# A change to a kernel

A Trainium2 kernel in raw Bass. Each change is traced through the code before it is run; then its result is given, and at the end why.

## The inputs

The reference program's inputs, by name, type and shape:

~~~text
x: float32 [16, 112, 256]
ctx_1024: float32 [16, 375, 256]
mask_Bx1xS2_ik1: int32 [16, 1, 375]
L0_xattn_Wq: float32 [256, 256]
L0_xattn_bq: float32 [256]
L0_xattn_Wk: float32 [256, 256]
L0_xattn_bk: float32 [256]
L0_xattn_Wv: float32 [256, 256]
L0_xattn_bv: float32 [256]
L0_xattn_Wo: float32 [256, 256]
L0_xattn_bo: float32 [256]
L0_xattn_g0: float32 [256]
L0_xattn_beta0: float32 [256]
L0_ffn_gate_w: float32 [256, 8]
L0_ffn_gate_b: float32 [8]
L0_ffn_rw1: float32 [8, 256, 512]
L0_ffn_rb1: float32 [8, 512]
L0_ffn_rw2: float32 [8, 256, 512]
L0_ffn_rb2: float32 [8, 512]
L0_ffn_rw3: float32 [8, 512, 256]
L0_ffn_rb3: float32 [8, 256]
L0_ffn_sw1: float32 [2, 256, 512]
L0_ffn_sb1: float32 [2, 512]
L0_ffn_sw2: float32 [2, 256, 512]
L0_ffn_sb2: float32 [2, 512]
L0_ffn_sw3: float32 [2, 512, 256]
L0_ffn_sb3: float32 [2, 256]
L1_xattn_Wq: float32 [256, 256]
L1_xattn_Wk: float32 [256, 256]
L1_xattn_Wv: float32 [256, 256]
L1_xattn_Wo: float32 [256, 256]
L1_ffn_W: float32 [256, 256]
L1_ffn_b: float32 [256]
L1_ffn_V_r: float32 [256, 32]
L1_ffn_C: float32 [256, 32]
~~~

## The kernel

This version passes the check below. Parts that the changes do not touch are left out, as marked.

~~~python
from contextlib import ExitStack
import concourse.bass as bass
from concourse import mybir
F32 = mybir.dt.float32
BF16 = mybir.dt.bfloat16
I32 = mybir.dt.int32
ALU = mybir.AluOpType
AX_X = mybir.AxisListType.X
ACT = mybir.ActivationFunctionType
P = 128
B, S, D = 16, 112, 256
K = 375
KC = 125
NKC = K // KC
KP = (NKC - 1) * KC + P
C = D // P
G = 4
NG = B // G
GS = G * S
E, SE, H = 8, 2, 512
HM = H // P
NH, HD = 16, 16
NT_E = B * S // P
REGION = B * S + P
ROWS = E * REGION + E * P
# ... lines 26 to 31 stand in the diff
TWO_MINUS_ONES = -1.0 - 0xBF80 / 2.0 ** 23
class Count:
    def __init__(self, turn=0, per=0, base=0):
        self.turn, self.per, self.base, self.n = turn, per, base, 0
    def __call__(self, n=1):
        self.n += n
        return self.now()
    def now(self):
        return self.turn * self.per + (self.base + self.n)
def wait_alone(eng, always, semaphore, value):
    value = eng.to_reg(value)
    eng.wait_ge(always, 1)
    eng.wait_ge(semaphore, value)
def first_layer(nc, ctx, stages, then, dram, x_res, xh_moe, weight1, weight2, slots, expert_row, row_base, weights, mhalf, ps, bank, ident, ones, tiles_ready, scattered, new_semaphore, pool_semaphore, block):
    def sb(name, shape, dt=F32):
        return ctx.enter_context(nc.sbuf_tensor(name, shape, dt))
# ... lines 48 to 50 left out
    (ctxT, ctxn, mask_i, drop, keep, sc, scm, probs, pT, uT, qT, xhT, xh), (wk1, wv1, cT, ka, kr, va), (sw1, sw2, sw3, gluT) = stages
    add = drop
    GE = G * E
    given = gluT[:].rearrange("p m t -> p (m t)")
# ... lines 55 to 57 left out
    cols = sb("cols", [P, 3, C])
    bqk = sb("bqk", [P, C])
# ... lines 60 to 66 stand in the diff
    gw = sb("gw", [P, C, E])
    gb = sb("gb", [S, E])
    sb12 = sb("sb12", [P, 2, SE * HM])
    sb3_b = sb("sb3_b", [S, SE, D])
# ... lines 71 to 79 left out
    rsum = sb("rsum", [S, G])
    rrec = sb("rrec", [S, G])
# ... lines 82 to 87 stand in the diff
    steps = sb("steps", [S, NT_E])
    tiles = sb("tiles", [S, NTILE])
# ... lines 90 to 100 left out
    both = sb("both", [S, G, E])
# ... lines 102 to 104 left out
    places = sb("places", [S, 2, B], I32)
    counts = sb("counts", [S, NG, E])
# ... lines 107 to 113 stand in the diff
    started = sb("started", [S, NTILE, SEG])
    begun = sb("begun", [S, NTILE])
# ... lines 116 to 122 left out
    behind, within = (started[:].rearrange("p t e -> p (t e)")[:, k * B * NTILE:(k + 1) * B * NTILE].rearrange("p (b t) -> p b t", b=B) for k in range(2))
# ... lines 124 to 127 left out
    s = {n: sem(n) for n in (
        "qk_in", "bias_in", "vo_in", "ident_in", "x_in0", "x_in1", "x_in2", "x_in3", "small_in", "wk1_in", "wv1_in", "shared_in", "route_in",
        "ctx_in0", "ctx_in1", "ctx_in2", "ctx_in3", "cT_in0", "cT_in1", "cT_in2", "k_out0", "k_out1", "v_out0", "v_out1",
# ... lines 131 to 137 stand in the diff
    NORMS = {("x", 0): 0, ("x", 1): 1, ("a", 0): 2, ("h", 0): 3, ("x", 2): 4, ("a", 1): 5, ("h", 1): 6, ("x", 3): 7,
             ("a", 2): 8, ("h", 2): 9, ("a", 3): 10, ("h", 3): 11}
    TURNS = {("x", 0): 0, ("x", 1): 1, ("h", 0): 2, ("x", 2): 3, ("h", 1): 4, ("x", 3): 5, ("h", 2): 6, ("h", 3): 7}
    U = SE * HM
    def up_in(i, m):
        if i == NG - 1:
            return (0, 1) if m % 2 else (4, 5)
# ... lines 145 to 150 stand in the diff
    experts, second = then(s)
    @block.sync
    def _(sp):
        def load_inputs(i):
            sp.dma_start(x_res[:, i * G:(i + 1) * G, :], dram["x"][i * G:(i + 1) * G].rearrange("b s d -> s b d")).then_inc(s[f"x_in{i}"], 16)
# ... lines 156 to 190 left out
        for dst, name in ((g0_b, "g0"), (beta_b, "beta0")):
            sp.dma_start(dst[:], dram[name].rearrange("(o n) -> o n", o=1).to_broadcast([S, D])).then_inc(s["small_in"], 16)
# ... lines 193 to 206 left out
        for dst, name in ((before, "before"), (iota, "iota"), (lower, "lower"), (steps, "steps"), (tiles, "tiles"), (region, "region"), (partition, "partition")):
# ... lines 208 to 243 left out
    def _(pool):
# ... lines 245 to 260 left out
        def power(what, i):
            pool.wait_ge(s["mv_ready"], NORMS[what, i] + 1)
            of, to = (mv_x, rstd_x) if what == "x" else (mv, rstd)
# ... lines 264 to 266 left out
        def add_bias(i):
            pool.wait_ge(s["sb3_ready"], 2)
            pool.wait_ge(s["xh1_ready"], (i + 1) * G)
            pool.tensor_tensor(x_res[:, i * G:(i + 1) * G, :], x_res[:, i * G:(i + 1) * G, :],
                               sb3_b[:, 0, :].unsqueeze(1).to_broadcast([S, G, D]), ALU.add).then_inc(s["sb3_added"], 1)
        pool.memset(ones[:], 1.0).then_inc(s["ones_ready"], 1)
        pool.memset(mhalf[:], -0.5).then_inc(s["pool"], 1)
        pool.wait_ge(s["x_in0"], 16)
# ... lines 275 to 287 left out
        pool.tensor_scalar(sb3_b[:, 0, :], sb3_b[:, 0, :], 1.0 / SE, None, ALU.mult).then_inc(s["sb3_ready"], 1)
# ... lines 289 to 294 left out
        for i in range(NG):
# ... lines 296 to 309 left out
            power("a", i)
            if i + 1 == NG:
# ... lines 312 to 318 stand in the diff
        for j in range(G):
            pool.wait_ge(s["p12_ps"], (NG - 1) * U + j + 1)
# ... lines 321 to 323 left out
        for e in range(E):
            if e % 2 == 0:
                pool.wait_ge(s["p12_ps"], (NG - 1) * U + G + e // 2 + 1)
            pool.indirect_dma_start(out=dram["xg"], out_offset=bass.IndirectOffsetOnAxis(ap=pads[:, e:e + 1], axis=0),
# ... lines 328 to 331 left out
    def _(v):
        V, done = nc.vector, s["dve"]
        n = Count()
        stat_at = [0] * G
        def mean_var(what, i, src):
            to = mv_x if what == "x" else mv
# ... lines 338 to 340 left out
            for j in range(G):
                v.wait_ge(done, n.now() - (G - 1 - j))
                if j < G - 1:
                    V.bn_aggr(to[:, j, :], stat[:, j, :])
                else:
                    V.bn_aggr(to[:, j, :], stat[:, j, :]).then_inc(s["mv_ready"], 1)
        def normalized(what, i, dst, sign):
# ... lines 348 to 350 left out
            for j in range(G):
                V.tensor_scalar(dst(j), x_res[:, i * G + j, :], of[:, j, 0:1], by[:, j:j + 1],
                                ALU.subtract, ALU.mult).then_inc(sign, 1)
# ... lines 354 to 365 left out
        def scores(b):
# ... lines 367 to 378 left out
            V.tensor_scalar(nmx[:, j:j + 1], mx[:, j:j + 1], -1.0, None, ALU.mult).then_inc(s["max_ready"], 1)
# ... lines 380 to 384 left out
        def o_out(b):
# ... lines 386 to 390 left out
            V.scalar_tensor_tensor(o_sb[:, j, :], bank[7][0:S, D:2 * D], rrec[:, j:j + 1], bo_b[:],
                                   ALU.mult, ALU.add).then_inc(s["o_read"], 1)
# ... lines 393 to 403 left out
        def centred(i):
            v.wait_ge(s["mv_ready"], NORMS["a", i] + 1)
            for j in range(G):
                V.scalar_tensor_tensor(o_sb[:, j, :], o_sb[:, j, :], mv[:, j, 0:1], g0_b[:], ALU.subtract, ALU.mult).then_inc(done, 1)
                n()
        def scaled(i, at):
            v.wait_ge(s["rstd_ready"], NORMS["a", i] + 1)
            v.wait_ge(s["beta_added"], i + 1)
            for j in range(G):
                v.wait_ge(done, at - (G - 1 - j))
                V.scalar_tensor_tensor(x_res[:, i * G + j, :], o_sb[:, j, :], rstd[:, j:j + 1], x_res[:, i * G + j, :],
                                       ALU.mult, ALU.add).then_inc(done, 1)
                n()
        def hidden_stats(i):
            v.wait_ge(done, n.now())
# ... lines 419 to 435 stand in the diff
            v.wait_ge(s["k1_ready"], b + 1)
            V.tensor_tensor(kr[:], ps[:, 2:4, 0:KP], ka[:, b % 2, 0, :, :], ALU.subtract).then_inc(s["k_read"], 1)
# ... lines 438 to 442 left out
        def keys(b):
            keys_read(b)
            keys_parted(b)
# ... lines 446 to 449 left out
        def gates_below_top(i):
            v.wait_ge(s["l_ps"], i + 1)
            V.tensor_tensor(logits[:], bank[7][0:S, 0:GE].rearrange("p (g e) -> p g e", g=G), over_tokens(gb[:]), ALU.add).then_inc(s["l_read"], 1)
            v.wait_ge(s["l_read"], i + 1)
            V.tensor_reduce(top[:], logits[:], axis=AX_X, op=ALU.max).then_inc(done, 1)
            v.wait_ge(done, n())
            V.tensor_tensor(gates[:], logits[:], wide(top[:]), ALU.subtract).then_inc(s["sub_ready"], 1)
        def gates_weighted(i):
            v.wait_ge(s["exp_ready"], i + 1)
            V.tensor_reduce(top[:], gates[:], axis=AX_X, op=ALU.add).then_inc(done, 1)
# ... lines 460 to 462 left out
            V.tensor_tensor(gates[:], gates[:], wide(top[:]), ALU.mult).then_inc(done, 1)
            n()
        def chosen(i, weight, one):
            weight, one = weight[:, i * G:(i + 1) * G], one[:, i * G:(i + 1) * G, :]
            v.wait_ge(done, n.now())
            V.tensor_reduce(weight, gates[:], axis=AX_X, op=ALU.max).then_inc(done, 1)
# ... lines 469 to 471 left out
            V.tensor_scalar(hit[:], hit[:], -float(E), float(E), ALU.mult, ALU.add).then_inc(done, 1)
# ... lines 473 to 475 left out
            V.tensor_reduce(index[:], cand[:], axis=AX_X, op=ALU.min).then_inc(done, 1)
# ... lines 477 to 479 left out
        def first_out(i):
            v.wait_ge(done, n.now())
            V.scalar_tensor_tensor(gates[:].rearrange("p b e -> p (b e)"), one1[:, i * G:(i + 1) * G, :].rearrange("p b e -> p (b e)"), -2.0,
                                   gates[:].rearrange("p b e -> p (b e)"), ALU.mult, ALU.add).then_inc(done, 1)
            n()
        def both_chosen(i):
            v.wait_ge(done, n.now())
            V.tensor_tensor(both[:], one1[:, i * G:(i + 1) * G, :], one2[:, i * G:(i + 1) * G, :], ALU.add).then_inc(s["both_ready"], 1)
        def slotted(i):
# ... lines 489 to 500 left out
            for k, one in enumerate((one1, one2)):
                V.tensor_tensor(cand[:], one[:, group, :], slot[:], ALU.mult).then_inc(done, 1)
                v.wait_ge(done, n())
                V.tensor_reduce(slot_f[:, k, group], cand[:], axis=AX_X, op=ALU.add).then_inc(done, 1)
# ... lines 505 to 512 left out
        def tiles_counted():
            V.memset(upto[:, 0, :], 0.0).then_inc(done, 1)
            v.wait_ge(done, n())
            V.tensor_tensor(over[:], counts[:].rearrange("p g e -> p (g e)").unsqueeze(2).to_broadcast([S, SEG, NT_E]),
                            steps[:].unsqueeze(1).to_broadcast([S, SEG, NT_E]), ALU.is_gt).then_inc(done, 1)
            v.wait_ge(done, n())
            V.tensor_reduce(upto[:, 1:, :].rearrange("p g e -> p (g e)"), over[:], axis=AX_X, op=ALU.add).then_inc(done, 1)
            v.wait_ge(done, n())
            V.tensor_tensor(ntile[:], upto[:, 1:, :], upto[:, 0:NG, :], ALU.subtract).then_inc(done, 1)
# ... lines 522 to 531 stand in the diff
            V.tensor_copy(first[:, SEG:], before_g[:, NG:]).then_inc(done, 1)
            n()
            n()
        def segments_begun():
            v.wait_ge(done, n.now())
            V.tensor_tensor(started[:], tiles[:].unsqueeze(2).to_broadcast([S, NTILE, SEG]),
                            first[:, 1:].unsqueeze(1).to_broadcast([S, NTILE, SEG]), ALU.is_ge).then_inc(done, 1)
            v.wait_ge(done, n())
            V.tensor_reduce(begun[:], started[:], axis=AX_X, op=ALU.add).then_inc(done, 1)
            n()
        def experts_of_tiles():
            V.tensor_reduce(wraps[:], started[:, :, E - 1::E], axis=AX_X, op=ALU.add).then_inc(done, 1)
            n()
            V.scalar_tensor_tensor(row_of[:], upto[:, 0:NG, :], float(P), region[0:S, :].unsqueeze(1).to_broadcast([S, NG, E]),
                                   ALU.mult, ALU.add).then_inc(done, 1)
            v.wait_ge(done, n())
            V.scalar_tensor_tensor(expert_f[:], wraps[:], -float(E), begun[:], ALU.mult, ALU.add).then_inc(done, 1)
            V.scalar_tensor_tensor(at_first[:, 0:SEG], first[:, 0:SEG], -float(P), row_of[:].rearrange("p g e -> p (g e)"),
                                   ALU.mult, ALU.add).then_inc(done, 1)
            V.tensor_scalar(at_first[:, SEG:], first[:, SEG:], -float(P), float(E * REGION), ALU.mult, ALU.add).then_inc(done, 1)
# ... lines 552 to 556 left out
        def rows_of_tiles():
            v.wait_ge(done, n.now())
            V.tensor_tensor(started[:], started[:], jump[:].unsqueeze(1).to_broadcast([S, NTILE, SEG]), ALU.mult).then_inc(done, 1)
            v.wait_ge(done, n())
            V.tensor_reduce(base_f[:], started[:], axis=AX_X, op=ALU.add).then_inc(done, 1)
            n()
        def moves_of_tiles():
            v.wait_ge(done, n.now())
            V.scalar_tensor_tensor(base_f[:], tiles[:], float(P), base_f[:], ALU.mult, ALU.add).then_inc(done, 1)
            v.wait_ge(done, n())
            V.tensor_copy(row_base[:], base_f[0:1, :]).then_inc(tiles_ready, 1)
            V.scalar_tensor_tensor(shift[:], tiles[:], float(P), base_f[:], ALU.mult, ALU.subtract).then_inc(done, 1)
            n()
        def tiles_behind(k):
            v.wait_ge(done, n.now())
# ... lines 572 to 608 left out
        v.wait_ge(s["fold_ps"], 4)
# ... lines 610 to 641 left out
        for i in range(1, NG):
# ... lines 643 to 646 left out
            scores(b + 2)
            scores(b + 3)
# ... lines 649 to 657 stand in the diff
                keys_parted(b)
            elif i == NG - 1:
                keys_parted(b - 1)
            glu(i - 1, 1)
# ... lines 662 to 684 left out
            at = n.now()
            glu(i - 1, 6)
            scaled(i, at)
# ... lines 688 to 690 left out
            glu(i - 1, 7)
            if i > 1:
                keys_parted(b)
# ... lines 694 to 705 stand in the diff
                    keys_parted(b + 3)
        i = NG - 1
        shared_out(i - 1, 0)
        keys(13)
        shared_out(i - 1, 1)
# ... lines 711 to 714 left out
        chosen(i, weight2, one2)
        both_chosen(i)
# ... lines 717 to 726 stand in the diff
        experts_of_tiles()
        glu(i, 2)
        rows_of_tiles()
        glu(i, 3)
        moves_of_tiles()
        tiles_behind(0)
        glu(i, 4)
        slots_of_outputs(0)
        glu(i, 5)
        tiles_behind(1)
        glu(i, 6)
        slots_of_outputs(1)
# ... lines 739 to 752 stand in the diff
                a.wait_ge(s["T_ps"], TURNS[what, i] * C + (c + 1))
                A(dst[:, c, :], bank[6 + c][:, 0:GS], ACT.Copy).then_inc(s["T_ready"], 1)
        def queries(i):
            for m in range(C):
                a.wait_ge(s["q_ps"], i * C + (m + 1))
                A(qT[:, m, :], bank[4 + m][:, 0:GS], ACT.Identity, bias=bqk[:, m:m + 1]).then_inc(s["q_ready"], 1)
        def exps(b):
            j = b % G
            a.wait_ge(s["max_ready"], b + 1)
            A(probs[:, b % 2, :], scm[:, b % 2, :], ACT.Exp, bias=nmx[:, j:j + 1], accum_out=rsum[:, j:j + 1]).then_inc(s["p_ready"], 1)
        def p_out(b):
# ... lines 764 to 766 left out
            A(pT[:, b % 2, :], bank[6][0:KC, 0:NKC * S], ACT.Copy).then_inc(s["pT_ready"], 1)
        def silus(i, m):
            if i == 0 and m == 0:
                a.wait_ge(s["small_in"], 16 * 6)
            a.wait_ge(s["p12_ps"], i * U + (m + 1))
            if i or m >= 2:
                a.wait_ge(s["glu_ready"], i * U + (m - 1))
            A(silu[:, m % 2, :], bank[up_in(i, m)[0]][:, 0:GS], ACT.Silu, bias=sb12[:, 0, m:m + 1]).then_inc(s["silu_ready"], 1)
        def keys(b):
            a.wait_ge(s["k_ps"], b + 1)
            if b >= 2:
                a.wait_ge(s[f"k_out{b % 2}"], b // 2 * 16)
            A(ka[:, b % 2, 0, :, :], ps[:, 2:4, 0:KP], ACT.Copy).then_inc(s["k1_ready"], 1)
        def values(b):
            a.wait_ge(s["v_ps"], b + 1)
            if b >= 2:
                a.wait_ge(s[f"v_out{b % 2}"], b // 2 * 16)
            lo, hi = values_in(b)
            A(va[0:KC, b % 2, 0:2, :, 0:HD], bank[lo][0:KC, :].rearrange("p (c h d) -> p c h d", c=2, d=HD), ACT.Copy)
            A(va[0:KC, b % 2, 2, :, 0:HD], bank[hi][0:KC, 0:D].rearrange("p (h d) -> p h d", d=HD), ACT.Copy).then_inc(s["v_ready"], 1)
        turned_over("x", 0, xhT)
        a.wait_ge(s["folded"], 3)
        queries(0)
        exps(0)
        exps(1)
# ... lines 792 to 795 left out
        keys(0)
# ... lines 797 to 808 left out
        def gates_up(i):
            a.wait_ge(s["sub_ready"], i + 1)
            A(gates[:], gates[:], ACT.Exp).then_inc(s["exp_ready"], 1)
        for i in range(1, NG):
# ... lines 813 to 829 left out
            for m in range(4, U - 1):
                silus(i - 1, m)
            if i > 1:
                keys(b)
            else:
                values(b)
            silus(i - 1, U - 1)
            if i > 1 and b < NV:
# ... lines 838 to 849 stand in the diff
                    values(b + 3)
                else:
# ... lines 852 to 865 stand in the diff
        mm = nc.tensor.matmul
        def turn_over(what, i, src):
# ... lines 868 to 900 left out
        def gated(i):
# ... lines 902 to 906 left out
            last.then_inc(s["l_ps"], 1)
# ... lines 908 to 922 left out
        def o(b):
            t.wait_ge(s["uT_ready"], b + 1)
            for c in range(C):
                last = mm(bank[7][0:S, D:2 * D], uT[:, b % 2, c * S:(c + 1) * S], wvo[:, c, :], start=c == 0, stop=c == C - 1)
            last.then_inc(s["o_ps"], 1)
        def up(i, m, halves=range(2)):
            if m == 0 and 0 in halves:
                t.wait_ge(s["shared_in"], 48)
# ... lines 931 to 937 stand in the diff
                if i < NG - 1:
# ... lines 939 to 945 stand in the diff
            for k in halves:
                for c in range(C):
                    last = mm(bank[up_in(i, m)[k]][:, 0:GS], (sw1, sw2)[k][:, e, c, h * P:(h + 1) * P], x1T[:, c, :], start=c == 0, stop=c == C - 1)
            if 1 in halves:
                last.then_inc(s["p12_ps"], 1)
        def down(i, j, blocks=range(U)):
            b = i * G + j
            if 0 in blocks:
# ... lines 954 to 965 stand in the diff
            return ctxT[:, b, :, :] if b < G else cT[:, (b - G) % 3, :, :]
        def keys(b, halves=range(C)):
            if 0 in halves:
                if b < G:
                    t.wait_ge(s[f"ctx_in{b}"], 48)
                else:
                    t.wait_ge(s[f"cT_in{(b - G) % 3}"], ((b - G) // 3 + 1) * 16)
                t.wait_ge(s["k_read"], b)
                if b > G:
                    t.wait_ge(s["v_ready"], min(b, NV))
            for m in halves:
                for c in range(C):
                    last = mm(ps[:, 2 + m, 0:KP], wk1[:, c, m * P:(m + 1) * P], context_T(b)[:, c, :], start=c == 0, stop=c == C - 1)
            if C - 1 in halves:
                last.then_inc(s["k_ps"], 1)
        def values(b, chunks=range(NKC)):
            if 0 in chunks:
                if b < G:
                    t.wait_ge(s["v_ready"], b)
                else:
                    t.wait_ge(s["k_read"], b + 1)
            for k in chunks:
                for c in range(C):
                    last = mm(bank[values_in(b)[k // 2]][0:KC, (k % 2) * D:(k % 2 + 1) * D], context_T(b)[:, c, k * KC:(k + 1) * KC],
                              wv1[:, c, :], start=c == 0, stop=c == C - 1)
            if NKC - 1 in chunks:
                last.then_inc(s["v_ps"], 1)
        def positions(i):
# ... lines 994 to 996 left out
            mm(bank[6][:, GE:2 * GE], ones[0:S, :], row, start=True, stop=True).then_inc(s["pos_ps"], 1)
# ... lines 998 to 1001 left out
        last.then_inc(s["fold_ps"], 1)
# ... lines 1003 to 1006 left out
        last.then_inc(s["fold_ps"], 1)
        t.wait_ge(s["ident_in"], 16)
        inputs_over(0)
        t.wait_ge(s["bias_in"], 32)
# ... lines 1011 to 1014 left out
        for k in range(C):
            mm(bank[5][0:S, GS + C:GS + C + 1], rep[:, 0, k, :], cols[:, 0, k:k + 1], start=k == 0, stop=k == C - 1)
        for k in range(C):
            last = mm(bank[5][0:S, 0:D], rep[:, 0, k, :], wq_t[:, k, :], start=k == 0, stop=k == C - 1)
        last.then_inc(s["fold_ps"], 1)
        inputs_in(0)
        scores(0)
# ... lines 1022 to 1028 stand in the diff
        p_T(1)
        scores(3)
# ... lines 1031 to 1033 left out
        keys(0)
        t.wait_ge(s["wv1_in"], 16)
        values(0)
# ... lines 1037 to 1054 left out
        for i in range(1, NG):
# ... lines 1056 to 1063 left out
            t.wait_ge(s["l_read"], i)
# ... lines 1065 to 1085 left out
            t.wait_ge(s["glu_ready"], (i - 1) * U + 6)
            if i > 1:
                keys(b)
            else:
                values(b)
            up(i - 1, 7)
            if i > 1 and b < NV:
                values(b)
                down(i - 1, 0, range(U // 2))
                keys(b + 1)
                down(i - 1, 0, range(U // 2, U))
            else:
# ... lines 1098 to 1113 stand in the diff
                    values(b + 3)
                else:
                    inputs_in(i + 1)
                    keys(b + 3)
# ... lines 1118 to 1121 left out
        down(i - 1, 1)
        gated(i)
        keys(14, (0,))
# ... lines 1125 to 1131 stand in the diff
            up(i, m)
        for j in range(G - 1):
            down(i, j)
        experts["tensor_ahead"](t, 0)
        down(i, G - 1, range(U // 2))
        experts["tensor_ahead"](t, 1)
        down(i, G - 1, range(U // 2, U))
        t.wait_ge(s["k_read"], B)
# ... lines 1140 to 1146 stand in the diff
        return new_semaphore(name)
    rw1, rw2, rw3 = weights
    h1, h2, rows, rowsT, rb12, rb3, y, w12 = tensors
    s = {n: sem("c_" + n) for n in (
        "rows_in0", "rows_in1", "rT_ps", "rT_ready", "p1_ps", "p2_ps", "h1_ready", "silu_ready", "h2_ready",
        "glu_ready", "y_ps", "y_ready", "bias_in0", "bias_in1", "w1_ready", "w2_ready")}
# ... lines 1153 to 1155 left out
    LAST = NTILE - 1
    def y_bank(n):
        return bank[6 - n % 2]
    def sync(sp):
        sp.wait_ge(tiles_ready, 2)
        sp.wait_ge(scattered, 16 * (2 * B + E))
        def load_last_bias(n, e):
            if n >= 2:
                sp.wait_ge(s["y_ready"], n - 1)
            sp.dma_start(rb3[:, n % 2, :], dram["rb3"][bass.ds(e, 1), :].to_broadcast([P, D])).then_inc(s[f"rb3_in{n % 2}"], 16)
        behind = None
        for n in range(NTILE):
            q = n % 2
            at = sp.value_load(row_base[0:1, n:n + 1], min_val=0, max_val=ROWS - P)
            if n >= 2:
                sp.wait_ge(s["rT_ps"], n - 1)
            sp.dma_start(rows[:, q, :], xg[bass.ds(at, P), :]).then_inc(s[f"rows_in{q}"], 16)
# ... lines 1173 to 1175 left out
            sp.dma_start(rb12[:, q, :], dram["rb12"][bass.ds(e, 1), :].rearrange("o (p x) -> (o p) x", p=P)).then_inc(s[f"bias_in{q}"], 16)
            if n:
                load_last_bias(n - 1, behind)
            behind = e
# ... lines 1180 to 1188 left out
        V = nc.vector
# ... lines 1190 to 1204 left out
            V.tensor_tensor(h2[:, q, :], h1[:, q, :], h2[:, q, :], ALU.mult).then_inc(s["glu_ready"], 1)
# ... lines 1206 to 1218 left out
    def scalar(a, beside):
        A = nc.scalar.activation
# ... lines 1221 to 1223 left out
        def silu(n):
# ... lines 1225 to 1260 left out
    def tensor(t, beside, shared_read):
        mm = nc.tensor.matmul
# ... lines 1263 to 1274 left out
        def down(n, e):
            q = n % 2
            t.wait_ge(s["glu_ready"], n + 1)
            if n >= 2:
                t.wait_ge(s["y_ready"], n - 1)
            for m in range(HM):
                last = mm(y_bank(n)[:, 0:D], h2[:, q, m * P:(m + 1) * P], rw3[:, e, m, :], start=m == 0, stop=m == HM - 1)
            last.then_inc(s["y_ps"], 1)
# ... lines 1283 to 1298 left out
def second_layer(nc, tensors, first, routed, dram, out, x_res, weight1, weight2, slots, mhalf, ps, bank, ident, new_semaphore, pool_semaphore):
# ... lines 1300 to 1324 left out
    AHEAD, LAST = slice(0, G - 1), slice(G - 1, G)
# ... lines 1326 to 1333 left out
    PAIR = {("score", b, g): g % 2 for b in range(2) for g in range(8)}
# ... lines 1335 to 1337 left out
    for use in pair_uses():
# ... lines 1339 to 1442 left out
    def add_bias(pool, i):
        pool.wait_ge(s["xh_ready"], (NORMS["f", i] + 1) * G)
        pool.wait_ge(s["weights_in"], 16 * 6)
        for j in range(G):
            at = x_res[:, i * G + j, :]
# ... lines 1448 to 1546 left out
    def vector_beside(v, n, m):
# ... lines 1548 to 1564 left out
    def vector(v, n):
        V, done = nc.vector, s["dve"]
# ... lines 1567 to 1588 left out
        def attended(i, js=slice(0, G)):
            for j in range(js.start, js.stop):
                at, count = part_of("o", i, j)
                v.wait_ge(s["o_ps"], i * G + count)
                V.tensor_tensor(x_res[:, i * G + j, :], at, x_res[:, i * G + j, :], ALU.add).then_inc(s["x3_ready"], 1)
        def bias_added(js):
            v.wait_ge(s["xh_ready"], NORMS["f", NG - 1] * G + js.stop)
            v.wait_ge(s["weights_in"], 16 * 6)
            at = x_res[:, (NG - 1) * G + js.start:(NG - 1) * G + js.stop, :]
            V.tensor_tensor(at, at, bf_b[:].unsqueeze(1).to_broadcast([S, js.stop - js.start, D]), ALU.add).then_inc(s["bl_added"], 1)
        def results(i, js=slice(0, G)):
# ... lines 1600 to 1603 left out
            for j in range(js.start, js.stop):
                at, count = part_of("f", i, j)
# ... lines 1606 to 1668 left out
    def query_out(a, i, m, at):
# ... lines 1670 to 1672 left out
        nc.scalar.activation(qr[:, m, :], at[:, 0:GS], ACT.Copy, scale=0.25).then_inc(s["q1_ready"], 1)
    def chunk_out(a, what, i, c, at):
        a.wait_ge(s["T_ps"], TN + TURNS[what, i] * C + (c + 1))
        nc.scalar.activation(xhT[:, c, :], at[:, 0:GS], ACT.Copy).then_inc(s["T_ready"], 1)
# ... lines 1677 to 1679 left out
    def load_queries(a, i):
        a.wait_ge(s["q_out"], (i + 1) * 16)
        parts = qscr[i].rearrange("s (d g) x -> d s (g x)", d=HD)
        for r in range(3):
            two = parts[:, 0:2, :] if r == 2 else parts[:, r + 1:r + 2, :].to_broadcast([HD, 2, NH * GS])
# ... lines 1685 to 1691 stand in the diff
        if 3 <= m < 6:
            dst, name = ((vrT, "vr_t"), (cfT, "cf_t"), (wf, "wf_t"))[m - 3]
            a.dma_start(dst[:], dram[name].rearrange("(c p) n -> p c n", p=P) if dst is wf else dram[name]).then_inc(s["weights_in"], 16)
        elif 6 <= m < 8:
            dst, name = ((wq1, "wq1_t"), (wo1, "wo1_t"))[m - 6]
            a.dma_start(dst[:], dram[name].rearrange("(c p) n -> p c n", p=P)).then_inc(s["weights_in"], 16)
        elif m == 8:
            a.dma_start(bf_b[:], dram["bf"].rearrange("(o n) -> o n", o=1).to_broadcast([S, D])).then_inc(s["weights_in"], 16)
# ... lines 1700 to 1716 left out
    def scalar(a):
        A = nc.scalar.activation
        def late_values(b):
# ... lines 1720 to 1722 left out
            A(va[:, b - NV, 2, :, 0:HD], bank[hi][0:KC, 0:D].rearrange("p (h d) -> p h d", d=HD), ACT.Copy).then_inc(s["v_ready"], 1)
# ... lines 1724 to 1726 left out
        def ahead_turned(k, banks):
            for c in range(C):
                a.wait_ge(s["T_ps"], TAIL + k + c + 1)
                A(xhL[:, c, 0:AHEAD.stop * S], banks[c][:, 0:AHEAD.stop * S], ACT.Copy).then_inc(s["T_ready"], 1)
# ... lines 1731 to 1835 left out
    def tensor(t):
        mm = nc.tensor.matmul
# ... lines 1838 to 1892 left out
        def outputs(b, q):
            t.wait_ge(s["p_ready"], (b * 4 + q) * NKC + NKC)
            for k in range(NKC):
                for h in range(QUAD):
                    values = vt[0:KC, b % 2] if b < NV else va[:, b - NV]
# ... lines 1898 to 2025 left out
        def project_part(what, js, w):
            for j in range(js.start, js.stop):
                at = o_of(PAIR["product", what, NG - 1], j) if j < LAST.start else bank[4][0:S, 0:D]
# ... lines 2029 to 2078 left out
            "vector_beside": vector_beside, "scalar_beside": scalar_beside, "tensor_beside": tensor_beside}
def build_program(nc, dram, outs):
    with ExitStack() as ctx, ExitStack() as semaphores:
        def sb(name, shape, dt=F32):
            return ctx.enter_context(nc.sbuf_tensor(name, shape, dt))
# ... lines 2084 to 2087 left out
        ps = ctx.enter_context(nc.psum_tensor("ps", [P, 8, 512], F32))
        bank = [ps[:, k, :] for k in range(8)]
        ident = sb("ident", [P, P])
        ones = sb("ones", [P, P])
        x_res = sb("x_res", [S, B, D])
# ... lines 2093 to 2100 left out
        dram = dict(dram)
        for name, shape, dt in (
                ("xg", [ROWS, D], F32), ("yscr", [NTILE * P, D], F32), ("kscr", [B, 3, P, C * KP], BF16),
                ("vscr", [B, P, NKC * NH * (HD + 1)], F32), ("qscr", [NG, 3, P, C * GS], BF16)):
            dram[name] = nc.dram_tensor(name, shape, dt, kind="Internal").ap()
        with ExitStack() as lent:
            own = named(lent, (
# ... lines 2108 to 2113 left out
        with ExitStack() as lent:
            attention = named(lent, (
                ("ctxT", [P, G, C, KP], F32), ("ctxn", [KC, G, NKC, D], F32), ("mask_i", [S, 2, K], I32), ("drop", [S, G, K], F32),
                ("keep", [S, G, K], F32), ("sc", [S, 2, K], F32), ("scm", [S, 2, K], F32), ("probs", [S, 2, K], F32),
                ("pT", [KC, 2, NKC * S], F32), ("uT", [P, 2, C * S], F32), ("qT", [P, C, GS], F32), ("xhT", [P, C, GS], F32),
# ... lines 2119 to 2123 left out
        weights = named(ctx, (("rw1", [P, E, C, H], F32), ("rw2", [P, E, C, H], F32), ("rw3", [P, E, HM, D], F32)))
# ... lines 2125 to 2131 stand in the diff
                ("h1", [P, 2, H], F32), ("h2", [P, 2, H], F32),
                ("rows", [P, 2, D], F32), ("rowsT", [P, 2, C * P], F32), ("rb12", [P, 2, 2 * HM], F32), ("rb3", [P, 2, D], F32),
                ("y", [P, 2, D], F32)))
            ahead = named(ctx, (
                ("wq1", [P, C, D], F32), ("wo1", [P, C, D], F32), ("wf", [P, C, D], F32), ("vrT", [32, D], F32), ("cfT", [32, D], F32),
                ("bf_b", [S, D], F32), ("identb", [P, P], BF16), ("d_stat", [S, G, 6], F32), ("d_mv", [S, G, 2], F32),
                ("d_rstd", [S, G], F32), ("yg", [S, G, 2, D], F32), ("d_xh", [S, G, D], F32), ("d_xhT", [P, C, GS], F32),
                ("qa", [P, 3, C, GS], BF16), ("qr", [P, C, GS], F32), ("kst_0", [P, NH, KP], BF16),
                ("qst_0", [P, NH, GS], BF16), ("d_wv1", [P, C, D], F32), ("cT_0", [P, C, KP], F32)))
            experts, routed = routed_experts(nc, of_experts + [w12], dram, expert_row, row_base, weights, first["rw_in"], ps, bank, ident, always,
# ... lines 2142 to 2145 left out
        first_layer(nc, lent, (attention, projected, (sw1, sw2, sw3, gluT)), then, dram, x_res, xh_moe, weight1, weight2,
                    slots, expert_row, row_base, weights, mhalf, ps, bank, ident, ones, tiles_ready, scattered, sem, sem, block)
def lay_out(inputs):
# ... lines 2149 to 2165 left out
    out["lower"] = np.tile(np.tril(np.ones((E, E), np.float32), -1), (S, 1, 1))
# ... lines 2167 to 2169 left out
    out["tiles"] = np.tile(np.arange(NTILE, dtype=np.float32), (S, 1))
# ... lines 2171 to 2178 left out
def kernel(**inputs):
# ... lines 2180 to 2184 left out
    dram = {name[3:]: nc.dram_tensor(name, a.shape, mybir.dt.from_np(a.dtype), kind="ExternalInput").ap()
# ... lines 2186 to 2190 left out
~~~

## The check

Each version is built for the chip and then run in the instruction-level simulator with its race detector on. The run must end, and the outputs must be finite and agree with the reference within bounds. A version can fail by a data race, a semaphore race, a deadlock, NaN or inf, wrong values, a read of memory that it has not written, or a refusal by the build. The simulator fills memory that was never written with NaN and refuses most reads of bytes that still belong to an earlier tile. The race detector takes semaphore waits and drains, with what follows from them, as order. Queue order serves between TensorE's matmuls and transposes, except in the row-tile case below; on another engine it does not order a compute instruction's write after an earlier compute instruction's read, whatever the distance. It also counts as data races, when nothing orders them, two engines on one PSUM bank and 32-partition quadrant, reads included; two matmuls from different row tiles of one tiling mode into one bank and quadrant; and two Pool instructions in which different Q7 cores both read or both write the same 16 partitions, the cores being counted from each operand's start partition. A wait on an engine's compute instruction covers its earlier compute instructions. Most reads of SBUF or PSUM bytes last written under another tensor's name are refused, padding included.

## Change 1, to the kernel above

~~~diff
--- before.py
+++ after.py
@@ -26,6 +26,9 @@
 DONE = tuple((2 * (i + 1) * GS + E * (P - 1)) // P for i in range(NG))
 NTILE = DONE[-1]
 SEG = NG * E
+EXTRA = P - S
+PAIR_TILES = GS * 2 // P
+SHARED = (0, G - 1, PAIR_TILES, PAIR_TILES + G - 1, 2 * PAIR_TILES)
 NV = 10
 EPS = 1e-5
 NEG = -1e9
@@ -60,7 +63,8 @@
     wqbk = sb("wqbk", [S, D])
     rep = sb("rep", [P, 2, C, S])
     cb = sb("cb", [S, 1])
-    bo_row = sb("bo_row", [1, D])
+    extra = sb("extra", [P, 2, D])
+    bo_row = extra[0:1, 1, :]
     bo_b = sb("bo_b", [S, D])
     g0_b = sb("g0_b", [S, D])
     beta_b = sb("beta_b", [S, D])
@@ -82,6 +86,7 @@
     o_sb = sb("o_sb", [S, G, D])
     x1T = sb("x1T", [P, C, GS])
     silu = sb("silu", [P, 2, GS])
+    spread = rep[:].rearrange("p k c t -> p (k c t)")[0:S, 0:D]
     iota = sb("iota", [S, E])
     before = sb("before", [S, S])
     lower = sb("lower", [S, E, E])
@@ -107,7 +112,7 @@
     over = sb("over", [S, SEG, NT_E])
     upto = sb("upto", [S, NG + 1, E])
     ntile = sb("ntile", [S, NG, E])
-    prod = sb("prod", [S, NG, E, E])
+    prod = over[:].rearrange("p g t -> p (g t)")[:, 0:NG * E * E].rearrange("p (g e f) -> p g e f", g=NG, e=E)
     before_e = sb("before_e", [S, NG, E])
     before_g = sb("before_g", [S, NG + 1])
     first = sb("first", [S, SEG + 1])
@@ -131,7 +136,7 @@
         "rw_in", "zeros_ready", "idle_rows", "pads_ready", "ones_ready", "dve", "pool", "rep_ready", "fold_ps", "folded", "sb3_ready",
         "mv_ready", "rstd_ready", "xh_ready", "xh1_ready", "T_ps", "T_ready", "q_ps", "q_ready", "offsets_ready",
         "s_ps", "s_read", "keep_ready", "kept", "max_ready", "p_ready", "pT_ps", "pT_ready", "u_ps", "uT_ready", "o_ps", "o_read",
-        "l_ps", "l_read", "p12_ps", "silu_ready", "glu_ready", "sh_ps", "sh_read", "sb3_added", "beta_added",
+        "l_ps", "l_read", "p12_ps", "silu_ready", "glu_ready", "sh_ps", "sh_read", "extra_ready", "sb3_added", "beta_added",
         "k_ps", "k1_ready", "k_read", "k2_ready", "k3_ready", "v_ps", "v_ready", "va_ready",
         "sub_ready", "exp_ready", "both_ready", "pos_ps", "pos_read", "slots_ready")}
     s.update({n: pool_semaphore(n) for n in ("mask_in0", "mask_in1", "mask_in2", "mask_in3")})
@@ -145,6 +150,19 @@
         return (2, 3) if m in (1, 3, 5) else (0, 1)
     def down_in(i, j):
         return (4 if i == NG - 1 else 0) + j % 2
+    extra_out = s["x_in0"], s["x_in1"]
+    def shared_tiles(i):
+        return SHARED[i + 1] - SHARED[i]
+    def load_spread(eng, i, j):
+        d = SHARED[i] + j
+        eng.wait_ge(s["extra_ready"], d + 1)
+        if d == PAIR_TILES:
+            eng.wait_ge(s["glu_ready"], (i - 1) * U + U)
+        at = d % PAIR_TILES * EXTRA
+        eng.dma_start(spread[at:at + EXTRA, :], extra[S:P, d % 2, :]).then_inc(extra_out[d % 2], 16)
+    def extra_free(eng, d):
+        if d >= 2:
+            eng.wait_ge(extra_out[d % 2], 16 + d // 2 * 16)
     def values_in(b):
         return (0, 1) if b < G else (2, 3)
     ctx.close()
@@ -312,7 +330,7 @@
                 scatter(i - 1, range(2, G))
             power("h", i)
             if 1 <= i < NG - 1:
-                pool.wait_ge(s["sh_read"], (i - 1) * G + 2)
+                pool.wait_ge(s["sh_read"], SHARED[i - 1] + 2)
                 add_beta(pool, i + 1)
                 scatter(i - 1)
         add_bias(NG - 1)
@@ -419,17 +437,47 @@
             mean_var("h", i, lambda j: x_res[:, i * G + j, :])
         def hidden_normalized(i):
             normalized("h", i, lambda j: xh_moe[:, i * G + j, :], s["xh1_ready"])
-        def glu(i, m):
+        def carry(i):
+            v.wait_ge(s["sh_ps"], SHARED[i])
+            V.tensor_copy(gluT[:].rearrange("p m (j t) -> p m j t", t=P)[:, :, :, S:P],
+                          gluT[:, :, (G - 1) * P:(G - 1) * P + G * EXTRA].rearrange("p m (j t) -> p m j t", t=EXTRA)).then_inc(done, 1)
+            n()
+        def glu(i, m, carried=0):
             v.wait_ge(s["silu_ready"], i * U + (m + 1))
-            if i and m == 0:
-                v.wait_ge(s["sh_ps"], i * G)
-            V.scalar_tensor_tensor(gluT[:, m, :], bank[up_in(i, m)[1]][:, 0:GS], sb12[:, 1, m:m + 1], silu[:, m % 2, :],
-                                   ALU.add, ALU.mult).then_inc(s["glu_ready"], 1)
+            if m == 0:
+                if i % 2:
+                    v.wait_ge(done, carried)
+                elif i:
+                    v.wait_ge(s["sh_ps"], SHARED[i])
+            def part(to, first, tokens, width, sign=False):
+                at = slice(first, first + tokens)
+                op = V.scalar_tensor_tensor(to, bank[up_in(i, m)[1]][:, at].rearrange("p (j t) -> p j t", t=width), sb12[:, 1, m:m + 1],
+                                            silu[:, m % 2, at].rearrange("p (j t) -> p j t", t=width), ALU.add, ALU.mult)
+                if sign:
+                    op.then_inc(s["glu_ready"], 1)
+            slots_of = gluT[:, m, :].rearrange("p (j t) -> p j t", t=P)
+            if i % 2:
+                part(slots_of[:, :, 0:S], 0, GS, S, True)
+            else:
+                own, last = (G - 1) * S, (G - 1) * EXTRA
+                part(slots_of[:, 0:G - 1, 0:S], 0, own, S)
+                part(slots_of[:, 0:G - 1, S:P], own, last, EXTRA)
+                part(gluT[:, m, (G - 1) * P:(G - 1) * P + G * EXTRA].rearrange("p (j t) -> p j t", t=EXTRA), own + last, S - last, EXTRA, True)
         def shared_out(i, j):
-            b = i * G + j
+            b, d = i * G + j, SHARED[i] + j
+            v.wait_ge(s["sh_ps"], d + 1)
+            extra_free(v, d)
+            V.tensor_copy(extra[P - 32:P, d % 2, :], bank[down_in(i, j)][P - 32:P, 0:D]).then_inc(s["extra_ready"], 1)
             v.wait_ge(s["sb3_added"], i + 1)
-            v.wait_ge(s["sh_ps"], b + 1)
             V.scalar_tensor_tensor(x_res[:, b, :], bank[down_in(i, j)][0:S, 0:D], 1.0 / SE, x_res[:, b, :], ALU.mult, ALU.add).then_inc(s["sh_read"], 1)
+        def spread_out(q):
+            b = 2 * q * G + G - 1
+            tiles = (q + 1) * PAIR_TILES
+            v.wait_ge(extra_out[0], 16 + (tiles + 1) // 2 * 16)
+            v.wait_ge(extra_out[1], 16 + tiles // 2 * 16)
+            v.wait_ge(s["sb3_added"], 2 * q + 1)
+            V.scalar_tensor_tensor(x_res[:, b, :], spread, 1.0 / SE, x_res[:, b, :], ALU.mult, ALU.add).then_inc(done, 1)
+            n()
         def keys_read(b):
             if b:
                 v.wait_ge(s["k3_ready"], b)
@@ -522,10 +570,10 @@
             V.tensor_reduce(before_g[:], upto[:], axis=AX_X, op=ALU.add).then_inc(done, 1)
             n()
             v.wait_ge(done, n())
-            V.tensor_tensor(prod[:], lower[:].unsqueeze(1).to_broadcast([S, NG, E, E]),
+            V.tensor_tensor(prod, lower[:].unsqueeze(1).to_broadcast([S, NG, E, E]),
                             ntile[:].unsqueeze(2).to_broadcast([S, NG, E, E]), ALU.mult).then_inc(done, 1)
             v.wait_ge(done, n())
-            V.tensor_reduce(before_e[:], prod[:], axis=AX_X, op=ALU.add).then_inc(done, 1)
+            V.tensor_reduce(before_e[:], prod, axis=AX_X, op=ALU.add).then_inc(done, 1)
             v.wait_ge(done, n())
             V.tensor_tensor(first[:, 0:SEG].rearrange("p (g e) -> p g e", e=E), before_e[:],
                             before_g[:, 0:NG].unsqueeze(2).to_broadcast([S, NG, E]), ALU.add).then_inc(done, 1)
@@ -649,9 +697,11 @@
             u_out(b)
             o_out(b)
             output_stat(b)
+            if i == NG - 1:
+                spread_out(0)
             if i == 1:
                 keys_read(b)
-            glu(i - 1, 0)
+            glu(i - 1, 0, n.now() if i == 1 else carried)
             u_out(b + 1)
             gates_weighted(i - 1)
             if i == 1:
@@ -694,12 +744,21 @@
             hidden_normalized(i)
             if i + 1 < NG:
                 input_normalized(i + 1)
-                shared_out(i - 1, 0)
-                keys(b + 1)
-                shared_out(i - 1, 1)
-                shared_out(i - 1, 2)
-                keys(b + 2)
-                shared_out(i - 1, 3)
+                if i % 2:
+                    keys(b + 1)
+                    shared_out(i - 1, 0)
+                    shared_out(i - 1, 1)
+                    keys(b + 2)
+                    shared_out(i - 1, 2)
+                    carry(i)
+                    carried = n.now()
+                else:
+                    shared_out(i - 1, 0)
+                    keys(b + 1)
+                    shared_out(i - 1, 1)
+                    shared_out(i - 1, 2)
+                    keys(b + 2)
+                    shared_out(i - 1, 3)
                 offsets(i + 1)
                 keys_read(b + 3)
                 if b + 3 < NV:
@@ -717,10 +776,11 @@
         slotted(i)
         keys(14)
         shared_out(i - 1, 2)
-        shared_out(i - 1, 3)
+        carry(i)
+        carried = n.now()
         rows_behind()
         tiles_counted()
-        glu(i, 0)
+        glu(i, 0, carried)
         keys(15)
         glu(i, 1)
         segments_begun()
@@ -739,14 +799,18 @@
         glu(i, 7)
         for j in range(G):
             shared_out(i, j)
-        experts["vector"](v, lambda m: second["vector_beside"](v, n, m))
+        def beside(m):
+            if m == 3:
+                spread_out(1)
+            second["vector_beside"](v, n, m)
+        experts["vector"](v, beside)
         second["vector"](v, n)
     @block.scalar
     def _(a):
         A = nc.scalar.activation
         a.dma_start(wq_t, dram["wq_t"].rearrange("(c p) n -> p c n", p=P)).then_inc(s["qk_in"], 16)
         a.dma_start(cols[:], dram["qkv_bias"]).then_inc(s["bias_in"], 16)
-        a.dma_start(bo_row[:], dram["bo"].rearrange("(o n) -> o n", o=1)).then_inc(s["bias_in"], 16)
+        a.dma_start(bo_row, dram["bo"].rearrange("(o n) -> o n", o=1)).then_inc(s["bias_in"], 16)
         a.dma_start(ident[:], dram["identity"]).then_inc(s["ident_in"], 16)
         def turned_over(what, i, dst):
             for c in range(C):
@@ -838,12 +902,17 @@
                 values(b)
             if i + 1 < NG:
                 keys(b + 1)
+                load_spread(a, i - 1, 0)
+                if i % 2 == 0:
+                    load_spread(a, i - 1, 1)
                 if b + 1 < NV:
                     values(b + 1)
+                load_spread(a, i - 1, 2 - i % 2)
                 keys(b + 2)
                 turned_over("x", i + 1, xhT)
                 if b + 2 < NV:
                     values(b + 2)
+                load_spread(a, i - 1, 3 - i % 2)
                 if b + 3 < NV:
                     keys(b + 3)
                     queries(i + 1)
@@ -852,14 +921,24 @@
                     queries(i + 1)
                     keys(b + 3)
         keys(13)
+        load_spread(a, NG - 2, 0)
         turned_over("h", NG - 1, x1T)
+        load_spread(a, NG - 2, 1)
         gates_up(NG - 1)
         keys(14)
+        load_spread(a, NG - 2, 2)
         silus(NG - 1, 0)
         keys(15)
         for m in range(1, U):
             silus(NG - 1, m)
-        experts["scalar"](a, second["scalar_beside"])
+        load_spread(a, NG - 1, 0)
+        load_spread(a, NG - 1, 1)
+        def beside(a, m):
+            if m == 1:
+                load_spread(a, NG - 1, 2)
+                load_spread(a, NG - 1, 3)
+            second["scalar_beside"](a, m)
+        experts["scalar"](a, beside)
         second["scalar"](a)
     @block.tensor
     def _(t):
@@ -931,7 +1010,8 @@
                 if i == NG - 1:
                     t.wait_ge(s["s_read"], B)
                 else:
-                    t.wait_ge(s["sh_read"], i * G)
+                    t.wait_ge(s["sh_read"], SHARED[i])
+                    t.wait_ge(s["extra_ready"], SHARED[i])
                 if i == 0:
                     t.wait_ge(s["v_ready"], G)
             elif m == 1:
@@ -939,7 +1019,8 @@
                     t.wait_ge(s["k_read"], (i + 1) * G + (i == 0))
                     t.wait_ge(s["v_ready"], min((i + 1) * G, NV))
                 else:
-                    t.wait_ge(s["sh_read"], i * G)
+                    t.wait_ge(s["sh_read"], SHARED[i])
+                    t.wait_ge(s["extra_ready"], SHARED[i])
             elif m > 1:
                 t.wait_ge(s["glu_ready"], i * U + (m if i < NG - 1 and m == U - 1 else m - 1))
             e, h = divmod(m, HM)
@@ -954,12 +1035,13 @@
                 if j < 2:
                     t.wait_ge(s["glu_ready"], i * U + (U if i < NG - 1 else U - 1))
                 else:
-                    t.wait_ge(s["sh_read"], b - 1)
+                    t.wait_ge(s["sh_read"], SHARED[i] + j - 1)
+                    t.wait_ge(s["extra_ready"], SHARED[i] + j - 1)
             for m in blocks:
                 if i == NG - 1 and m == U - 1:
                     t.wait_ge(s["glu_ready"], i * U + U)
                 e, h = divmod(m, HM)
-                last = mm(bank[down_in(i, j)][0:S, 0:D], gluT[:, m, j * S:(j + 1) * S], sw3[:, e, h, :], start=m == 0, stop=m == U - 1)
+                last = mm(bank[down_in(i, j)][:, 0:D], gluT[:, m, j * P:(j + 1) * P], sw3[:, e, h, :], start=m == 0, stop=m == U - 1)
             if U - 1 in blocks:
                 last.then_inc(s["sh_ps"], 1)
         def context_T(b):
@@ -1022,7 +1104,7 @@
         scores(1)
         for k in range(C):
             mm(bank[2][0:S, D:2 * D], rep[:, 1, k, :], wo[:, k, :], start=k == 0, stop=False)
-        mm(bank[2][0:S, D:2 * D], ones[0:1, 0:S], bo_row[:], start=False, stop=True).then_inc(s["fold_ps"], 1)
+        mm(bank[2][0:S, D:2 * D], ones[0:1, 0:S], bo_row, start=False, stop=True).then_inc(s["fold_ps"], 1)
         p_T(0)
         scores(2)
         u(0)
@@ -1098,16 +1180,21 @@
                 keys(b + 1)
                 down(i - 1, 0)
             if i + 1 < NG:
-                down(i - 1, 1)
-                values(b + 1)
-                down(i - 1, 2)
+                if i % 2:
+                    values(b + 1)
+                    down(i - 1, 1)
+                else:
+                    down(i - 1, 1)
+                    values(b + 1)
+                    down(i - 1, 2)
                 keys(b + 2)
                 t.wait_ge(s["pos_read"], i)
                 inputs_over(i + 1)
-                down(i - 1, 3, range(U // 2))
+                behind = shared_tiles(i - 1) - 1
+                down(i - 1, behind, range(U // 2))
                 if b + 2 < NV:
                     values(b + 2)
-                down(i - 1, 3, range(U // 2, U))
+                down(i - 1, behind, range(U // 2, U))
                 if b + 3 < NV:
                     keys(b + 3)
                     inputs_in(i + 1)
@@ -1125,7 +1212,6 @@
         keys(14, (1,))
         down(i - 1, 2)
         positions(i)
-        down(i - 1, 3)
         up(i, 0)
         keys(15)
         for m in range(1, U):
@@ -1140,7 +1226,7 @@
         t.wait_ge(s["v_ready"], NV)
         t.wait_ge(s["slots_ready"], NG)
         t.wait_ge(s["rw_in"], 3 * 16 * E)
-        experts["tensor"](t, second["tensor_beside"], lambda: t.wait_ge(s["sh_read"], B))
+        experts["tensor"](t, second["tensor_beside"], lambda: t.wait_ge(s["sh_read"], SHARED[NG]))
         second["tensor"](t)
 def routed_experts(nc, tensors, dram, expert_row, row_base, weights, weights_in, ps, bank, ident, always, tiles_ready, scattered, new_semaphore, pool_semaphore):
     def sem(name):
@@ -1685,7 +1771,7 @@
             a.dma_start(qst[i % 2][r:DEPTH:3, :, :].rearrange("p h t -> p (h t)"), two).then_inc(s[f"qs_in{i % 2}"], 16)
     def scalar_beside(a, m):
         if m == 3:
-            a.wait_ge(first["sh_read"], B)
+            a.wait_ge(first["sh_read"], SHARED[NG])
             for q in range(2):
                 a.wait_ge(s[f"k_out{q}"], B // 2 * 16)
                 a.wait_ge(s[f"v_out{q}"], NV // 2 * 16)
@@ -2125,7 +2211,7 @@
         lent = ExitStack()
         sw1, sw2, xh_moe, sw3, gluT = named(lent, (
             ("sw1", [P, SE, C, H], F32), ("sw2", [P, SE, C, H], F32), ("xh_moe", [S, B, D], F32), ("sw3", [P, SE, HM, D], F32),
-            ("gluT", [P, SE * HM, GS], F32)))
+            ("gluT", [P, SE * HM, G * P], F32)))
         def then(first):
             (w12,) = named(ctx, (("w12", [P, 2, C, H], F32),))
             of_experts = named(ctx, (
~~~

### Trace

1. Hunks in order.
- Constants: EXTRA = 16, PAIR_TILES = 448·2//128 = 7, SHARED = (0, 3, 7, 10, 14).
- `bo_row` becomes `extra[0:1, 1, :]` of a new `extra` [128, 2, 256].
- `spread` is a view of `rep`, [112, 256].
- `prod` is a view of `over`.
- New semaphore `extra_ready`.
- `extra_out` = `x_in0`, `x_in1`; `load_spread` and `extra_free` are added.
- Pool wait on `sh_read` becomes SHARED[i-1]+2.
- VectorE: `carry`, split `glu`, `shared_out` with a PSUM copy, `spread_out`.
- `prod` loses `[:]`.
- VectorE schedule: `spread_out(0)`, `carried`, three or four `shared_out` per group, `spread_out(1)` inside `beside`.
- ScalarE: `bo_row` load, `load_spread` calls.
- TensorE: waits by SHARED plus `extra_ready`; `down` writes 128 partitions; `down(2, 3)` removed; `shared_read` waits for 14.
- `scalar_beside` waits for 14; `gluT` widens to 512 columns.

2. Layout. Even group: batches 0..2 fill slot columns 0:112; batch 3's first 48 tokens fill columns 112:128 of slots 0..2; the remaining 64 go to columns 384:448. `carry` moves those to columns 112:128 of slots 0..3. Source 384:448 and destinations 112, 240, 368, 496 (+16) are disjoint; 368:384 ends just before the source. Tile d%7 yields tokens 16·(d%7) onward: 0..47 from three tiles, 48..111 from four. `sb3` is added per batch as before. The values line up.

3. Unwritten reads. `down(1, 3)` reads 384:512: 384:496 from odd `glu`, 496:512 from `carry`. `down(0, j)` reads only slots 0..2, all written. `extra[112:128]` lies inside the copy to 96:128. `bo_row` sits on partition 0, apart from those copies. `prod` needs 256 columns of `over`'s 32·14 = 448; `over`'s reduce is followed by `v.wait_ge(done, n())` before `prod` is written. `spread` is filled by seven DMAs under `rep`'s name. No unwritten read shows.

4. Legality and space. The copy starts at partition 96 on both sides, fp32, one PSUM input. Each `part` has one PSUM input and one SBUF input with 3-D patterns. `spread_out` has two SBUF inputs from partition 0. Growth is about 1 KiB for `extra` and 2 KiB for `gluT`, less 1 KiB for `prod`; the total cannot be formed from the printed lines.

5. `carry` against `glu`. `carry(1)` waits `sh_ps` ≥ 3, so all reads of `gluT` by `down(0, ·)` are done, and those waited on `glu_ready` 8, which covers the unsignalled parts. `glu(1, 0)` waits `done` ≥ `carried` before overwriting 384:448; later m follow that wait. `glu(2, 0)` waits `sh_ps` ≥ 7. `down(1, 0)` waits `glu_ready` 16, a later VectorE instruction than `carry`. Closed.

6. PSUM. `down(i, j≥2)` waits `sh_read` and `extra_ready` ≥ SHARED[i]+j-1, which is tile d-2, same bank. `up` waits both at SHARED[i]. The `sh_read` instruction follows the copy, so waits on 14 cover all copies. Both readers are on VectorE, so no two engines meet there.

7. Counts on `extra_out`. Each starts at 16 from `load_inputs`. `extra_free(d=2)` waits `x_in0` ≥ 32, the input load plus d=0; d=3 waits `x_in1` ≥ 32; d=13 waits 16+96, odd d 1..11, six loads. `spread_out(0)` waits 80 and 64: d=0,2,4,6 and 1,3,5. `spread_out(1)` waits 128 on both. One slot has one load in flight, since load d+2 waits `extra_ready` d+3, which follows `extra_free`.

8. Could the original wait `x_in1` ≥ 16 be met by load d=1 instead? Load d=1 follows `down(0, 1)`, late in trip i=1. The waits on `x_in1` are left out; NORMS puts ("x", 1) second, so that wait precedes group 0's "h" norm, which `down(0, ·)` depends on. `x_in0` is likewise consumed first.

9. ScalarE indices. i=1: j = 0, 1, 2. i=2: j = 0, 1, 2, 3. Tail: d = 7, 8, 9, then 10..13. All fourteen are loaded once.

10. Deadlock, trip i=1. ScalarE: keys(5), load d0, values(5), load d1, keys(6). VectorE: keys(5), out0, out1, keys(6), out2. TensorE: down0, values(5), down1, keys(6). `out1` needs `down1`, which needs only `values(5)` issued after `k_read` 6. ScalarE then reaches keys(6). `out2` needs load d0 and `down(0, 2)`, which comes after `inputs_over(2)` and surrounds `values(6)` (`k_read` 7, given by keys(6)). ScalarE's `turned_over("x", 2)` and values(6) come before load d2. No cycle.

11. Trip i=2 (b=8). VectorE: out3, keys(9), out4, out5, keys(10), out6. ScalarE: keys(9), load3, load4, values(9), load5, keys(10). TensorE: down0 halves around keys(9), down1, values(9), down2, keys(10). `out3` needs the second half of down0, after TensorE keys(9), which waits `k_read` 9 and `v_ready` 9, given earlier. Load5 needs out5, which needs down2 and load3. TensorE keys(10) waits `v_ready` 10 from values(9), issued before load5. This runs through.

12. Tail. Load d7 waits `extra_ready` 8 and `glu_ready` ≥ (2-1)·8+8 = 16. `load_spread` is called with the group index 2, so 16 is the end of `glu(1, ·)`, reached in trip i=2. The order ScalarE load7, turned_over, load8, gates_up, keys(14), load9 matches VectorE out7, keys(13), out8, gates, keys(14), out9; no cycle shows.

13. Does load d7 overwrite `spread[0:16]` after `spread_out(0)` has read it? `spread_out(0)` stands in trip i=3, before `glu(2, 0)`, so `glu_ready` 16 does not cover it; 17 would. The other wait is `extra_ready` ≥ 8, incremented by the copy in `shared_out(2, 0)`, which VectorE issues after trip i=3. The check states that a wait on an engine's compute instruction covers its earlier compute instructions, so that wait covers `spread_out(0)`. Independently, ScalarE's `silus(2, 2)` waits `glu_ready` 17 earlier. The weak constant is harmless.

14. `rep` readers. The fold matmuls read `rep` before `down(0, 0)`; load d0 follows `extra_ready` 1, after `sh_ps` 1, a later TensorE instruction. Any later user of `rep` would be in left-out lines.

15. `x_res` batches 3 and 11. `spread_out(0)` waits `sb3_added` 1 and follows `hidden_normalized(0)`. `spread_out(1)` waits `sb3_added` 3 and runs at m == 3, just before `vector_beside(v, n, 3)`. Does the second layer read batch 11, or batch 3, without a wait? Batch 3 is covered by `done` waits in trip 3. Batch 11 was formerly final at `sh_read` 12; now it signals only `done`. `vector_beside` and `experts["vector"]` are left out, so when group 2 is first touched is not visible; `n` is passed on and counts the increment.

16. Lifetime of `rep` and `extra`. They are `ctx` tensors of `first_layer`, released at `ctx.close()`. Loads d12, d13 and `spread_out(1)` run during the expert phase. `then` allocates after the close, but through the outer `ctx`; how its tensors overlap is decided in left-out lines. `scalar_beside` at m == 3 waits `sh_read` 14, `k_out`, `v_out`, then loads `vrT`, `cfT`, `wf`, `wq1`; none of these waits covers `spread_out(1)`, issued later than out13. `w12` is allocated first, 8 KiB, and `then` tensors can land on released bytes: `h1`, `rows`, `rowsT` are written from the first expert tile. The addresses cannot be formed, so the overlap stays unproven. The same-engine neighbour: ScalarE `beside` at m == 1 waits `extra_ready` 13, 14, which need only loads 10, 11.

17. Weighing. No printed line gives a certain fault. The riskiest new access is load d7 onto `spread`, closed by `eng.wait_ge(s["extra_ready"], d + 1)`. A race through reuse of `rep` or `extra` bytes remains possible but rests on unseen lines. The forecast is a pass.

Verdict before the run: it passes the check (chance of passing: 57 in 100).

### Result

The version passed the check. It also gave the right result on a Trainium2 chip.

## Why change 1 passed

A near version failed with a data race:

~~~text
PsumBankConflict: PSUM bank conflict (core 0): Activation READ(ps) and the earlier DVE READ(ps) both use PSUM bank 0, partitions 96-127, and nothing orders them: the earlier instruction is DVE instruction #253 and engine Activation is only synchronized with DVE instructions through #241.
[cut]
~~~

From that version to this one (the hunks that bear on the fault; one other is left out):

~~~diff
--- before.py
+++ after.py
@@ -465,13 +465,10 @@
                 part(gluT[:, m, (G - 1) * P:(G - 1) * P + G * EXTRA].rearrange("p (j t) -> p j t", t=EXTRA), own + last, S - last, EXTRA, True)
         def shared_out(i, j):
-            b = i * G + j
-            v.wait_ge(s["sb3_added"], i + 1)
-            v.wait_ge(s["sh_ps"], SHARED[i] + j + 1)
-            V.scalar_tensor_tensor(x_res[:, b, :], bank[down_in(i, j)][0:S, 0:D], 1.0 / SE, x_res[:, b, :], ALU.mult, ALU.add).then_inc(s["sh_read"], 1)
-        def extra_kept(i, j):
-            d = SHARED[i] + j
+            b, d = i * G + j, SHARED[i] + j
             v.wait_ge(s["sh_ps"], d + 1)
             extra_free(v, d)
             V.tensor_copy(extra[P - 32:P, d % 2, :], bank[down_in(i, j)][P - 32:P, 0:D]).then_inc(s["extra_ready"], 1)
+            v.wait_ge(s["sb3_added"], i + 1)
+            V.scalar_tensor_tensor(x_res[:, b, :], bank[down_in(i, j)][0:S, 0:D], 1.0 / SE, x_res[:, b, :], ALU.mult, ALU.add).then_inc(s["sh_read"], 1)
         def spread_out(q):
             b = 2 * q * G + G - 1
@@ -853,10 +849,4 @@
             A(va[0:KC, b % 2, 0:2, :, 0:HD], bank[lo][0:KC, :].rearrange("p (c h d) -> p c h d", c=2, d=HD), ACT.Copy)
             A(va[0:KC, b % 2, 2, :, 0:HD], bank[hi][0:KC, 0:D].rearrange("p (h d) -> p h d", d=HD), ACT.Copy).then_inc(s["v_ready"], 1)
-        def extra_out(i, j):
-            d = SHARED[i] + j
-            a.wait_ge(s["sh_ps"], d + 1)
-            extra_free(a, d)
-            A(extra[P - 32:P, d % 2, :], bank[down_in(i, j)][P - 32:P, 0:D], ACT.Copy).then_inc(s["extra_ready"], 1)
-            load_spread(a, i, j)
         turned_over("x", 0, xhT)
         a.wait_ge(s["folded"], 3)
@@ -913,15 +903,15 @@
             if i + 1 < NG:
                 keys(b + 1)
-                extra_out(i - 1, 0)
+                load_spread(a, i - 1, 0)
                 if i % 2 == 0:
-                    extra_out(i - 1, 1)
+                    load_spread(a, i - 1, 1)
                 if b + 1 < NV:
                     values(b + 1)
-                extra_out(i - 1, 2 - i % 2)
+                load_spread(a, i - 1, 2 - i % 2)
                 keys(b + 2)
                 turned_over("x", i + 1, xhT)
                 if b + 2 < NV:
                     values(b + 2)
-                extra_out(i - 1, 3 - i % 2)
+                load_spread(a, i - 1, 3 - i % 2)
                 if b + 3 < NV:
                     keys(b + 3)
@@ -932,10 +922,10 @@
                     keys(b + 3)
         keys(13)
-        extra_out(NG - 2, 0)
+        load_spread(a, NG - 2, 0)
         turned_over("h", NG - 1, x1T)
-        extra_out(NG - 2, 1)
+        load_spread(a, NG - 2, 1)
         gates_up(NG - 1)
         keys(14)
-        extra_out(NG - 2, 2)
+        load_spread(a, NG - 2, 2)
         silus(NG - 1, 0)
         keys(15)
~~~

The change makes `down` write all 128 partitions, so its bank has two readers: the sum over `bank[down_in(i, j)][0:S, 0:D]` and the copy of `[P - 32:P, 0:D]`. With S = 112 the sum reaches partitions 96 to 111, inside the copy's quadrant, 96 to 127.

The rule is in the Trainium skill's page "PSUM — Partial Sum Buffer": two different engines on one bank and quadrant collide, read against read included. The message agrees with it.

In the near version ScalarE made the copy in `extra_out`, waiting on `sh_ps` ≥ d + 1 and `extra_free`. VectorE's `shared_out` waited on the same `sh_ps` count. Neither waited for the other. The message reports an Activation read and an earlier DVE read (#253) of bank 0, partitions 96-127, with ScalarE synchronized only through #241. The pair is likely `shared_out(0, 0)` and `extra_out(0, 0)`, since `down_in(0, 0)` is 0; the message does not name them. The tail calls for group 2 have the same form, but no message reports them.

This version keeps the sum and moves the copy: `V.tensor_copy(extra[P - 32:P, d % 2, :], bank[down_in(i, j)][P - 32:P, 0:D])` stands in `shared_out`, so one engine makes both reads. ScalarE's `load_spread` touches SBUF only and waits for `extra_ready` ≥ d + 1.

The trace in hindsight. Step 6 decided it: "Both readers are on VectorE". Step 17 ranked load d7 as riskiest; the near version failed at the PSUM copy.

Step 10, "needs only `values(5)`", is false: `down(0, 1)` also waits `glu_ready` ≥ 8, already met for `down(0, 0)`.

Step 16, "need only loads 10, 11", is false: those two copies also wait `sh_ps` ≥ 13 and ≥ 14.

Steps 8, 14, 15 and 16 rested on left-out lines, as did `silus(2, 2)` in step 13; the printed `silus(2, 4)` waits for 19. The pass settles for the check the doubts on batch 11, on reuse of `rep` and `extra` bytes, and on space; the chip run gave the right result.

To carry over. When a change adds a second reader to a PSUM bank, list each reader's engine and the 32-partition quadrants it spans; a read of 0:112 shares a quadrant with a read of 96:128. Readers on different engines that share a quadrant of the bank need a wait between them, not just the same wait on the matmul.
